# A change to a kernel

A Trainium2 kernel in raw Bass. Each change is traced through the code before it is run; then its result is given, and at the end why.

## The inputs

From the reference program:

~~~python
kernel_name = 'mk_decoder_postln_d1_seqx_r8_7aa371'
~~~

The reference program's inputs, by name, type and shape:

~~~text
x: float32 [2, 256, 256]
ctx_512: float32 [2, 512, 64]
L0_attn_Wq_down: float32 [64, 256]
L0_attn_bq_down: float32 [64]
L0_attn_Wkv_down: float32 [64, 256]
L0_attn_bkv_down: float32 [64]
L0_attn_Wq_up: float32 [128, 64]
L0_attn_bq_up: float32 [128]
L0_attn_Wk_up: float32 [128, 64]
L0_attn_bk_up: float32 [128]
L0_attn_Wv_up: float32 [256, 64]
L0_attn_bv_up: float32 [256]
L0_attn_Wo: float32 [256, 256]
L0_attn_bo: float32 [256]
L0_xattn_Wq: float32 [2048, 256]
L0_xattn_w_kc_q: float32 [16, 128, 192]
L0_xattn_w_kc_kv: float32 [16, 128, 64]
L0_xattn_W_qr: float32 [16, 192, 64]
L0_xattn_W_kr: float32 [16, 64, 64]
L0_xattn_Wo: float32 [256, 2048]
L0_ffn_gate: float32 [8, 256]
L0_ffn_expert_bias: float32 [8]
L0_ffn_w1: float32 [8, 128, 256]
L0_ffn_w2: float32 [8, 256, 128]
L0_ffn_w3: float32 [8, 128, 256]
L0_ffn_shared_w1: float32 [128, 256]
L0_ffn_shared_w2: float32 [256, 128]
L0_ffn_shared_w3: float32 [128, 256]
~~~

## The kernel

This version passes the check below. Parts that the changes do not touch are left out, as marked.

~~~python
from contextlib import ExitStack
import concourse.bass as bass
from concourse import mybir
F32 = mybir.dt.float32
F32R = mybir.dt.float32r
BF16 = mybir.dt.bfloat16
ACT = mybir.ActivationFunctionType
ALU = mybir.AluOpType
AX = mybir.AxisListType
P = 128
D = 256
T = 512
NT = T // P
SEQ = 256
NH = 16
HD = 16
NQUAD = NH // 4
NPAIR = NH // 2
LK = 512
DC = 64
NKC = LK // P
# ... lines 22 to 24 left out
NUNIT = 2 * NPAIR
NGRP = 2 * NQUAD
ALAG = 3
LAG = 2
NQ = 2 * LAG + 1
def decoder_layer(nc, x, ctx, Wq_down, bq_down, Wkv_down, bkv_down, Wq_up, bq_up, Wk_up, bk_up, Wv_up,
# ... lines 31 to 33 left out
    with stack:
        def sb(name, shape, dt=F32, scope=stack):
            return scope.enter_context(nc.sbuf_tensor(name, shape, dt))
        def sem(name):
            return stack.enter_context(nc.semaphore(name))
# ... lines 39 to 50 left out
        probs = sb("probs", [P, 2, NKC, 512])
# ... lines 52 to 63 left out
        kv_dup = sb("kv_dup", [P, 2 * NKC, 2, DC])
        KA = sb("KA", [P, 2 * LK], F32R)
# ... lines 66 to 68 left out
        mv = sb("mv", [P, 3, NT, 2])
        rstd = sb("rstd", [P, 3, NT, 2])
        early = ExitStack()
        ca = ExitStack()
        dense = sb("dense", [P, 2, 2, T], scope=ca)
        dhi = sb("dhi", [P, 2, 2, T], F32R, scope=ca)
        dlo = sb("dlo", [P, 2, 2, T], F32R, scope=ca)
        rc = sb("rc", [P, T], scope=ca)
# ... lines 77 to 91 stand in the diff
        wqr1 = sb("wqr1", [P, NPAIR, DC], scope=early)
        wo = sb("wo", [P, 2, NH * P], scope=early)
        wckv = sb("wckv", [P, NH, DC], scope=early)
        C_sb = sb("C_sb", [P, 3, D], scope=early)
        D_sb = sb("D_sb", [P, D], scope=early)
        WoT_sb = sb("WoT_sb", [P, 2, D], scope=early)
        wkrT = sb("wkrT", [P, NPAIR, P], scope=early)
        WoP_nat = sb("WoP_nat", [P, 2, NH, 32], scope=early)
        kv_scope = ExitStack()
        kv_raw = sb("kv_raw", [P, 2 * NKC, DC], scope=kv_scope)
        kvc_sb = sb("kvc_sb", [P, NKC, DC], scope=kv_scope)
        kvs_sb = sb("kvs_sb", [P, NKC, DC], scope=kv_scope)
        kv_tmp = sb("kv_tmp", [P, 2 * NKC, DC], scope=kv_scope)
        kv_scope.close()
        QS = sb("QS", [P, NPAIR, T], F32R, scope=early)
        KS = sb("KS", [P, NPAIR, T], F32R, scope=early)
        wkr = sb("wkr", [P, NPAIR, P], scope=early)
        bo_row = sb("bo_row", [P, D], scope=early)
        bv_row = sb("bv_row", [P, D], scope=early)
        bias_d = sb("bias_d", [P, 1], scope=early)
        bias_u = sb("bias_u", [P, 4], scope=early)
        early.close()
# ... lines 114 to 142 left out
        before = sb("before", [P, NE, NE], scope=late)
# ... lines 144 to 147 left out
        ps = stack.enter_context(nc.psum_tensor("ps", [P, 8, 512], F32))
        ld_x = sem("ld_x")
        ld_down = sem("ld_down")
        ld_up = sem("ld_up")
        ld_wos = sem("ld_wos")
        ld_bias = sem("ld_bias")
        ld_rope = sem("ld_rope")
        ld_bv = sem("ld_bv")
        ld_bo = sem("ld_bo")
# ... lines 157 to 162 stand in the diff
        zeros_ready = sem("zeros_ready")
        ones_ready = sem("ones_ready")
        xT_ps = sem("xT_ps")
        xT_act = sem("xT_act")
        xT_dve = sem("xT_dve")
        wd_ps = sem("wd_ps")
        wd_sb = sem("wd_sb")
# ... lines 170 to 179 left out
        half_sb = sem("half_sb")
        rot_tmp = sem("rot_tmp")
        rot_sb = sem("rot_sb")
        v_ps = sem("v_ps")
        v_sb = sem("v_sb")
        v_init = sem("v_init")
        hi_sb = sem("hi_sb")
        lo_sb = sem("lo_sb")
        scratch_w = [sem(f"scratch_w{h}") for h in range(2)]
# ... lines 189 to 191 left out
        mhi_sb = sem("mhi_sb")
        msplit_sb = sem("msplit_sb")
        mT_ps = sem("mT_ps")
        mT_sb = sem("mT_sb")
        m_ld = [sem(f"m_ld{i}") for i in range(NGRP)]
        exp_ps = sem("exp_ps")
        exp_sb = sem("exp_sb")
# ... lines 199 to 204 stand in the diff
        C_out = sem("C_out")
        D_ps = sem("D_ps")
        D_out = sem("D_out")
        M_ps = sem("M_ps")
        M_out = sem("M_out")
        WoT_ps = sem("WoT_ps")
        WoT_out = sem("WoT_out")
# ... lines 212 to 215 left out
        kvT_sb = sem("kvT_sb")
        kvT_lo = sem("kvT_lo")
# ... lines 218 to 265 left out
        wo_view = xWo.rearrange("(c p) n -> p c n", p=P)
        @block.sync
        def _(sp):
            sp.dma_start(x_nat[:], x_rows).then_inc(ld_x, 16)
            sp.dma_start(wd_nat[0:DC, :], Wkv_down).then_inc(ld_down, 16)
            sp.dma_start(wd_nat[DC:P, :], Wq_down).then_inc(ld_down, 16)
            sp.dma_start(wu_nat[:, 0:DC], Wk_up).then_inc(ld_up, 16)
            sp.dma_start(wu_nat[:, DC:P], Wq_up).then_inc(ld_up, 16)
            sp.dma_start(wv_nat[:], Wv_up.rearrange("(c p) l -> p c l", p=P)).then_inc(ld_up, 16)
# ... lines 275 to 302 stand in the diff
                    sp.dma_start(scratch[half, kq, :, 0:HD, :], dhi[:, kq, half, :].bitcast(F32)).then_inc(scratch_w[half], 16)
                    sp.wait_ge(lo_sb, 2 * half + kq + 1)
                    sp.dma_start(scratch[half, kq, :, HD:, :], dlo[:, kq, half, :].bitcast(F32)).then_inc(scratch_w[half], 16)
            def heads_in(half):
                sp.wait_ge(scratch_w[half], 64)
                if half == 0:
                    sp.wait_ge(ones_ready, 1)
                    sp.wait_ge(kv_rot, 10)
                for par in range(2):
                    k_rows, q_rows = (scratch[half, kq].rearrange("(p two) r t -> two r p t", two=2)[par] for kq in range(2))
                    r0, slots = 64 * par, slice(4 * half, 4 * half + 4)
# ... lines 314 to 326 stand in the diff
            products_1(1)
            products_2(1)
            for i in range(NGRP):
                b, g = i // NQUAD, i % NQUAD
                if i in (1, 3):
                    products_1(2 + i // 2)
                    products_2(2 + i // 2)
# ... lines 334 to 341 left out
            sp.wait_ge(exp_sb, 4 * NGRP)
# ... lines 343 to 353 left out
        def _(pool):
# ... lines 355 to 375 left out
            for b in range(2):
                bs = slice(NKC * b, NKC * b + NKC)
# ... lines 378 to 410 left out
            pool.wait_ge(exp_sb, 4 * NGRP)
# ... lines 412 to 421 left out
            for n in range(NUNIT + LAG - 1):
                m = n - LAG
                if m >= 0:
                    s = m % 2
                    pool.wait_ge(xexp_sb, NKC * m + 2)
# ... lines 427 to 429 left out
                    for kc in range(2, NKC):
                        pool.wait_ge(xexp_sb, NKC * m + kc + 1)
# ... lines 432 to 434 left out
                    reciprocal_root(0, n - 1)
                if n == NPAIR + LAG + 2:
                    reciprocal_root(1, 0)
                if n == NPAIR + LAG + 3:
                    reciprocal_root(1, 1)
            reciprocal_root(1, 2)
            reciprocal_root(1, 3)
            for t in range(NT):
                reciprocal_root(2, t)
        STEPS = 5
        PRE = 5
        def up_bank(q):
            return 4 + q % 3
        def scaled_bank(q):
            return (6, 7)[q % 2] if q < NE else (7, 1)[q % 2]
        def v_bank(t):
            return (4, 0)[t // 2]
        def query_bank(n):
            return 5 if n == 1 else 6
        @block.tensor
        def _(pe):
# ... lines 456 to 480 left out
            for kq in range(2):
                rows = slice(DC * kq, DC * kq + DC)
# ... lines 483 to 487 left out
            pe.wait_ge(half_sb, 1)
            for t in range(NT):
                mm = pe.matmul(ps[:, v_bank(t), (t % 2) * D:(t % 2) * D + D], lat[0:DC, t * P:(t + 1) * P], WvT[:],
                               start=True, stop=True)
            mm.then_inc(v_ps, 1)
            def attn_max(i, j):
                b, g = i // NQUAD, i % NQUAD
# ... lines 495 to 501 stand in the diff
                if n >= 2:
                    pe.wait_ge(max_sb, n - 1)
                for k in range(2):
                    h = 4 * g + hp + 2 * k
                    r0 = 64 * (h % 2)
                    mm = pe.matmul(ps[:, n % 2, k * SEQ:(k + 1) * SEQ], QS[r0:r0 + KROWS, h // 2, t * P:(t + 1) * P],
                                   KS[r0:r0 + KROWS, h // 2, b * SEQ:(b + 1) * SEQ], start=True, stop=True)
                mm.then_inc(max_ps, 1)
            def attn_maxT(i):
                pe.wait_ge(msplit_sb, i + 1)
                pe.wait_ge(WoT_out, sum(1 for k in range(min(PRE + 4 * i + 6, STEPS * NPAIR)) if k % STEPS == 1))
                for u in range(2):
                    mm = pe.transpose(ps[0:8, 7, u * P:(u + 1) * P],
                                      msplit[:, i % 2, u, :, :].rearrange("p h s -> p (h s)"), ident[:])
                mm.then_inc(mT_ps, 1)
            def attn_exp(i, j):
                b, g = i // NQUAD, i % NQUAD
                h = 4 * g + j
                n = 4 * i + j
                r0 = 64 * (h % 2)
                if j == 0:
                    pe.wait_ge(m_ld[i], 64)
                if n == 0:
                    pe.wait_ge(wop_sb, 1)
                if n >= 2:
                    pe.wait_ge(exp_sb, n - 1)
                for kc in range(2):
                    mm = pe.matmul(ps[:, 2 + n % 2, kc * SEQ:(kc + 1) * SEQ],
                                   KS[r0:r0 + KROWS + 2, h // 2, b * SEQ + kc * P:b * SEQ + (kc + 1) * P],
                                   QS[r0:r0 + KROWS + 2, h // 2, b * SEQ:(b + 1) * SEQ], start=True, stop=True)
                mm.then_inc(exp_ps, 1)
            def attn_pv(i):
# ... lines 534 to 540 stand in the diff
                                       probs[:, i % 2, hh, kc * SEQ:(kc + 1) * SEQ], start=(kc == 0), stop=(kc == 1),
                                       tile_position=(0, 32 * hh))
                mm.then_inc(pv_done, 1)
            def attn_sum(i):
                b, g = i // NQUAD, i % NQUAD
                if i == 0:
                    pe.wait_ge(consts, 8)
                pe.wait_ge(ct_sb, i + 1)
                pe.matmul(ps[:, 4, SEQ:2 * SEQ], sel[:], CT[:, g, b * SEQ:(b + 1) * SEQ], start=True, stop=True).then_inc(sum_ps, 1)
            def attn_proj(t, o, gs):
                pe.wait_ge(cn_sb, NQUAD * (t // 2 + 1))
                for g in gs:
                    mm = pe.matmul(o, CN[:, g, t * P:(t + 1) * P], WoPT[:, g, :], start=(g == 0), stop=(g == NQUAD - 1))
                if NQUAD - 1 in gs:
                    mm.then_inc(proj_ps[0], 1)
            def normed_T(k, src, t, bank_no):
                pe.wait_ge(norm_sb[k], t + 1)
                for c in range(2):
                    mm = pe.transpose(ps[:, bank_no, c * P:(c + 1) * P], src[:, t, c * P:(c + 1) * P], ident[:])
# ... lines 560 to 575 stand in the diff
                mm.then_inc(wkr_ps, 1)
            def padded_wo_T():
                pe.wait_ge(wkr_sb, 1)
                pe.wait_ge(wop_pad, 2)
                for g in range(4):
                    for c in range(2):
                        mm = pe.transpose(ps[:, 2 + g // 2, (g % 2) * D + c * P:(g % 2) * D + (c + 1) * P],
                                          WoP_nat[:, c, 4 * g:4 * g + 4, :].rearrange("p h r -> p (h r)"), ident[:])
                mm.then_inc(wop_ps, 1)
            def step_C(p):
# ... lines 586 to 588 left out
                    pe.wait_ge(M_out, p)
                    pe.wait_ge(U_out, p)
                    pe.wait_ge(D_out, p)
                for k in range(2):
                    pe.matmul(ps[:, 5, k * D:(k + 1) * D], wcq[:, 2 * p + k, 0:P], wq[:, 2 * p + k, :], start=True, stop=True)
                for k in range(2):
                    mm = pe.matmul(ps[DC * k:DC * k + DC, 6, 0:D], wcq[:, 2 * p + k, P:192], wq[:, 2 * p + k, :],
                                   start=True, stop=True)
# ... lines 597 to 603 stand in the diff
                    pe.wait_ge(mT_sb, min(NGRP, (STEPS * p - 1 - PRE) // 4))
                for k in range(2):
                    for c in range(2):
                        mm = pe.transpose(ps[:, 7, k * D + c * P:k * D + (c + 1) * P],
                                          wo[:, c, (2 * p + k) * P:(2 * p + k + 1) * P], ident[:])
# ... lines 609 to 615 stand in the diff
                    pe.matmul(o, wqr0[:, 2 * p + k, :], C_sb[:, k, :], start=True, stop=False)
                    mm = pe.matmul(o, wqr1[DC * k:DC * k + DC, p, :], C_sb[DC * k:DC * k + DC, 2, :], start=False, stop=True)
                mm.then_inc(D_ps, 1)
            def step_U(p):
                pe.wait_ge(WoT_out, p + 1)
                for k in range(2):
                    mm = pe.matmul(ps[DC * k:DC * k + DC, 5, 0:D], wckv[:, 2 * p + k, :], WoT_sb[:, k, :],
# ... lines 623 to 640 left out
            for k in range(PRE):
                step(k)
            for i in range(NGRP + ALAG - 1):
                for j in range(4):
                    if i < NGRP:
# ... lines 646 to 648 left out
                    if i >= ALAG:
                        attn_exp(i - ALAG, j)
                    if i >= ALAG + 2 and j == 0:
                        attn_sum(i - ALAG - 2)
                    if i >= ALAG + 1 and j == 2:
                        attn_pv(i - ALAG - 1)
                    if i == NGRP and j >= 2:
                        if j == 2:
                            pe.wait_ge(max_sb, 4 * NGRP)
                        attn_proj(j - 2, ps[:, j - 2, 0:D], range(NQUAD))
                    if i == NGRP + 1 and j >= 2:
                        normed_T(0, x1, j - 2, j - 2)
                    k = PRE + 4 * i + j
                    if k < STEPS * NPAIR:
                        step(k)
                    if 1 <= i <= NGRP and j == 1:
# ... lines 665 to 680 left out
            def xmax(n, r):
# ... lines 682 to 690 left out
                q = slice(qt * P, qt * P + P)
                o = bank(u % 2)
                pe.matmul(o, QA[:, s, hh, q], KA[:, b * LK:(b + 1) * LK], start=True, stop=False)
                pe.matmul(o, QB[0:DC, s, hh, q], KB[0:DC, b * LK:(b + 1) * LK],
                          start=False, stop=True).then_inc(xmax_ps, 1)
            def xmaxT(n):
                pe.wait_ge(xmsplit_sb, n + 1)
                pe.wait_ge(qlo_sb, 2 * min(NUNIT, n + 3))
# ... lines 699 to 704 left out
            def xexp(n, kc):
                b = n // NPAIR
                u = NKC * n + kc
# ... lines 708 to 710 left out
                if u == 0:
                    pe.wait_ge(exp_sb, 4 * NGRP)
# ... lines 713 to 716 left out
                pe.matmul(o, KA[:, k0:k0 + P], QA[:, s, :, :], start=True, stop=False)
                pe.matmul(o, KB[:, k0:k0 + P], QB[:, s, :, :], start=False, stop=True).then_inc(xexp_ps, 1)
            def xsum(n):
                if n == NUNIT - 1:
                    pe.wait_ge(xlast_sb, NKC - 1)
                else:
                    pe.wait_ge(xadd_sb, 3 * n + 3)
                for hh in range(2):
                    mm = pe.matmul(ps[DC * hh:DC * hh + DC, 4 + n % 2, SEQ:2 * SEQ], ones64[:],
                                   psums[:, n % 2, hh * SEQ:(hh + 1) * SEQ], start=True, stop=True)
                mm.then_inc(xsum_done, 1)
            def xpv(n, kc):
# ... lines 729 to 735 stand in the diff
                    mm = pe.matmul(ps[DC * hh:DC * hh + DC, 4 + n % 2, 0:SEQ], kv_dup[:, NKC * b + kc, 0, :],
                                   probs[:, n % 2, kc, hh * SEQ:(hh + 1) * SEQ], start=(kc == 0), stop=(kc == NKC - 1))
                if kc == NKC - 1:
                    mm.then_inc(xpv_done, 1)
            def expert_weights(e):
                if e == 0:
                    pe.wait_ge(nT_sb[0], NT)
# ... lines 743 to 767 left out
            def out_proj(t, p):
# ... lines 769 to 774 left out
                if t >= 2 and p == 0:
                    pe.wait_ge(xmax_sb, 4 * NUNIT)
# ... lines 777 to 787 left out
            def scaled_T(b, e):
                q = NE * b + e
                if q == 0:
                    pe.wait_ge(xm_sb, 2 * NUNIT)
# ... lines 792 to 803 left out
            def up(q):
                b, e = q // (NE + 1), q % (NE + 1) - 1
                if q < 2:
                    pe.wait_ge(ctxn_sb, NUNIT - 1 + q)
# ... lines 808 to 821 left out
            def down(q):
                b, e = q // (NE + 1), q % (NE + 1) - 1
                pe.wait_ge(hid_sb, q + 1)
                if q == 0:
                    pe.wait_ge(xexp_sb, NKC * NUNIT)
# ... lines 827 to 829 left out
                        mm = pe.matmul(o, hsh[:, b, u * P:(u + 1) * P], sw2T[:], start=(u == 0), stop=False,
                                       skip_group_check=True)
                    else:
                        mm = pe.matmul(o, hid[:, q % 3, u * P:(u + 1) * P], w2T[:, e, :], start=False,
                                       stop=(e == NE - 1), skip_group_check=True)
                mm.then_inc(down_done, 1)
            query(0)
# ... lines 837 to 852 stand in the diff
                        if n == 3 and r == 0:
                            pe.wait_ge(mT_sb, NGRP)
                            pe.wait_ge(WoT_out, NPAIR)
                        if n == 4 and r == 0:
                            pe.wait_ge(r_sb[0], 3)
                        attn_proj(n - 1, ps[:, 7, 0:D], (2 * r, 2 * r + 1))
                    if n == 5 and r in (1, 3):
# ... lines 860 to 881 left out
                    if n == NUNIT:
                        out_proj(2, r)
                        out_proj(3, r)
                    if n == NUNIT + 1 and r >= 2:
                        out_proj(2, 2 + r)
                        out_proj(3, 2 + r)
                    if n >= NUNIT + 1:
                        scaled_T(0, 4 * (n - NUNIT - 1) + r)
                    if r == 1 and 1 <= n <= NUNIT:
                        xmaxT(n - 1)
                    if r == 3 and n + 2 < NUNIT:
# ... lines 893 to 926 left out
        def _(act):
            a = nc.scalar
            act.wait_ge(xT_ps, 1)
            a.activation(xT[:, 0, :], ps[:, 0, :], ACT.Copy).then_inc(xT_act, 1)
            act.wait_ge(wu_ps, 1)
            a.activation(WuT[:], ps[:, 3, 0:P], ACT.Copy).then_inc(wu_sb, 1)
            a.activation(WvT[:], ps[0:DC, 3, P:3 * P], ACT.Copy).then_inc(wu_sb, 1)
# ... lines 934 to 936 left out
            for kq in range(2):
                act.wait_ge(up_ps, 2 * kq + 1)
                a.activation(dense[:, kq, 0, :], ps[:, 2 * kq, :], ACT.Identity,
                             bias=bias_u[:, 2 * kq:2 * kq + 1]).then_inc(half_sb, 1)
                act.wait_ge(half_sb, kq + 1)
                a.activation(dhi[:, kq, 0, :], dense[:, kq, 0, :], ACT.Copy).then_inc(hi_sb, 1)
            for kq in range(2):
                act.wait_ge(rot_sb, kq + 1)
                a.activation(dhi[:, kq, 1, :], dense[:, kq, 1, :], ACT.Copy).then_inc(hi_sb, 1)
            def attn_exp(i, j):
                n = 4 * i + j
                act.wait_ge(exp_ps, n + 1)
# ... lines 949 to 954 stand in the diff
                    act.wait_ge(D_ps, p)
                a.activation(C_sb[:].rearrange("p a b -> p (a b)"),
                             ps[:, 5:7, :].rearrange("p a b -> p (a b)")[:, 0:3 * D], ACT.Copy).then_inc(C_out, 1)
            def step_WoT(p):
                act.wait_ge(WoT_ps, p + 1)
                if p >= 1:
                    act.wait_ge(U_ps, p)
                a.activation(WoT_sb[:].rearrange("p a b -> p (a b)"), ps[:, 7, :], ACT.Copy).then_inc(WoT_out, 1)
            def step_D(p):
# ... lines 964 to 966 left out
                a.activation(D_sb[:], ps[:, 6, D:2 * D], ACT.Copy).then_inc(D_out, 1)
            def step_U(p):
                act.wait_ge(U_ps, p + 1)
                a.activation(U_sb[:, p, :], ps[:, 5, 0:D], ACT.Copy).then_inc(U_out, 1)
            def step_M(p):
                act.wait_ge(M_ps, p + 1)
                a.activation(M_sb[:, :, p, :], ps[:, 5, D:2 * D].rearrange("p (c m) -> p c m", c=2), ACT.Copy).then_inc(M_out, 1)
            steps = [step_C, step_WoT, step_D, step_U, step_M]
            def attn_ct(i):
                b, g = i // NQUAD, i % NQUAD
                act.wait_ge(pv_done, i + 1)
                a.activation(CT[:, g, b * SEQ:(b + 1) * SEQ], ps[:, 4, 0:SEQ], ACT.Copy).then_inc(ct_sb, 1)
            def normed_T(k, dst, t, bank_no):
                act.wait_ge(nT_ps[k], t + 1)
                a.activation(dst[:, :, t * P:(t + 1) * P], ps[:, bank_no, 0:D].rearrange("p (c q) -> p c q", c=2),
                             ACT.Copy).then_inc(nT_sb[k], 1)
            def step(k):
                if k == 4:
                    act.wait_ge(wkr_ps, 1)
                    a.activation(wkrT[:].rearrange("p a b -> p (a b)"), ps[:, 2:4, :].rearrange("p a b -> p (a b)"),
                                 ACT.Copy).then_inc(wkr_sb, 1)
# ... lines 988 to 994 stand in the diff
            for k in range(PRE):
                step(k)
            for i in range(NGRP + ALAG - 1):
# ... lines 998 to 1003 stand in the diff
                        normed_T(0, x1T, j - 2, j - 2)
                    k = PRE + 4 * i + j
                    if k < STEPS * NPAIR:
# ... lines 1007 to 1012 stand in the diff
            def query_hi(n):
                act.wait_ge(q_ps, n + 1)
                for rows in range(2):
                    for hh in range(2):
                        h = slice(DC * hh, DC * hh + DC)
                        o = h if rows == 0 else slice(DC * (1 - hh), DC * (1 - hh) + DC)
                        a.activation(QA[o, n % NQ, hh, :], ps[h, query_bank(n), 0:SEQ], ACT.Copy).then_inc(qhi_sb, 1)
            def xexp(n, kc):
                u = NKC * n + kc
# ... lines 1022 to 1026 left out
            def expert_weights(e):
                act.wait_ge(ew_ps, e + 1)
                o = ps[:, 7, :].bitcast(BF16)
                a.activation(w13T[:, e, :, :, :].rearrange("p a b c -> p (a b c)"), o[:, 0:4 * P], ACT.Copy).then_inc(ew_sb, 1)
                a.activation(w2T[:, e, :], o[:, 4 * P:6 * P], ACT.Copy).then_inc(ew_sb, 1)
            def shared_weights(r):
                act.wait_ge(shw_ps, r + 1)
                if r < 2:
                    a.activation(sw13T[:, r].rearrange("p b c -> p (b c)"), ps[:, 7, 0:SEQ], ACT.Copy).then_inc(shw_sb, 1)
                elif r == 2:
                    a.activation(sw2T[:], ps[:, 7, 0:SEQ], ACT.Copy).then_inc(shw_sb, 1)
                else:
                    a.activation(gateT[:].rearrange("p a b -> p (a b)"), ps[:, 7, 0:2 * NE], ACT.Copy).then_inc(shw_sb, 1)
# ... lines 1040 to 1043 left out
            def scaled_T(q):
                act.wait_ge(xeT_ps, q + 1)
                a.activation(xe[:, q // NE, q % NE].rearrange("p c q -> p (c q)"),
                             ps[:, scaled_bank(q), 0:SEQ].bitcast(BF16), ACT.Copy).then_inc(xe_sb, 1)
# ... lines 1048 to 1052 left out
            def maxima_rows(n):
                act.wait_ge(xmT_ps, n + 1)
                for hh in range(2):
                    a.activation(QB[DC:DC + 4, n % NQ, hh, :], ps[0:4, 6, 0:SEQ], ACT.Copy,
                                 scale=own_rows[0:4, hh:hh + 1]).then_inc(xm_sb, 1)
            act.wait_ge(mask_set, 3)
            query_hi(0)
            query_hi(1)
            for n in range(NUNIT + LAG + 1):
                for r in range(4):
                    if LAG <= n < NUNIT + LAG:
# ... lines 1064 to 1069 stand in the diff
                        normed_T(0, x1T, 2 + r // 2, 7)
                    if r == 1 and 1 <= n <= NUNIT:
                        maxima_rows(n - 1)
                    if r == 3 and n + 2 < NUNIT:
                        query_hi(n + 2)
                    if n in (6, 7, 8, 9) and r % 2 == 0:
                        expert_weights(2 * (n - 6) + r // 2)
                    if n == NE + 2:
# ... lines 1078 to 1084 left out
                    if n >= NUNIT + 1:
                        scaled_T(4 * (n - NUNIT - 1) + r)
# ... lines 1087 to 1101 left out
        def _(dve):
# ... lines 1103 to 1111 left out
            for kq in range(2):
# ... lines 1113 to 1117 left out
                v.scalar_tensor_tensor(out=rtmp[:, 0, :], in0=ps[:, 2 * kq + 1, :], scalar=bias_u[:, 2 * kq + 1:2 * kq + 2],
                                       in1=rs[:], op0=ALU.add, op1=ALU.mult).then_inc(rot_tmp, 1)
                v.tensor_tensor(rtmp[:, 1, :], dense[:, kq, 0, :], rc[:], ALU.mult).then_inc(rot_tmp, 1)
                dve.wait_ge(rot_tmp, 2 * kq + 2)
# ... lines 1122 to 1125 left out
            dve.wait_ge(v_ps, 1)
            dve.wait_ge(ld_bv, 16)
            dve.wait_ge(v_init, 3)
            for tt in range(2):
                for k in range(2):
                    ins = v.tensor_tensor(V1[:, 2 * tt + k, :, 0:HD],
                                          ps[:, v_bank(2 * tt), k * D:(k + 1) * D].rearrange("p (h r) -> p h r", r=HD),
# ... lines 1133 to 1146 stand in the diff
            def norm_stats(k, t, src, base):
                if k < 2:
                    dve.wait_ge(proj_ps[k], t + 1)
                else:
                    dve.wait_ge(down_done, (NE + 1) * (t // 2 + 1))
                v.tensor_tensor(resid[:, t, :], src, base[:, t, :], ALU.add).then_inc(r_sb[k], 1)
                dve.wait_ge(r_sb[k], t + 1)
# ... lines 1154 to 1160 left out
            for i in range(NGRP + ALAG - 1):
                if i == NGRP + 1:
                    for t in range(2):
                        norm_apply(0, t, x1)
                for j in range(4):
                    if i < NGRP:
# ... lines 1167 to 1171 left out
                        v.tensor_reduce(mneg[:, i % 2, u, hp:4:2],
# ... lines 1173 to 1177 left out
                    if i >= ALAG + 2 and j == 0:
                        attn_norm(i - ALAG - 2)
                if i < NGRP:
# ... lines 1181 to 1183 left out
                    v.tensor_copy(mhi[:, i % 2], mneg[:, i % 2]).then_inc(mhi_sb, 1)
                    dve.wait_ge(mhi_sb, i + 1)
                    v.tensor_copy(msplit[:, i % 2, :, :, 0], mhi[:, i % 2].bitcast(F32))
                    v.tensor_tensor(msplit[:, i % 2, :, :, 1], mneg[:, i % 2], mhi[:, i % 2].bitcast(F32),
                                    ALU.subtract).then_inc(msplit_sb, 1)
                if i == NGRP:
# ... lines 1190 to 1192 left out
            def query_lo(n):
                for hh in range(2):
                    dve.wait_ge(qhi_sb, 4 * n + 4)
                    h = slice(DC * hh, DC * hh + DC)
# ... lines 1197 to 1213 left out
            def xrecip(n):
# ... lines 1215 to 1218 left out
                v.reciprocal(xrcp[:, n % 2, :], ps[:, 4 + n % 2, SEQ:2 * SEQ]).then_inc(xrcp_sb, 1)
# ... lines 1220 to 1224 left out
            def routing(b):
                ts = slice(2 * b, 2 * b + 2)
# ... lines 1227 to 1232 left out
                v.reciprocal(gsc[:, 1, ts], gsc[:, 0, ts]).then_inc(route[b], 1)
# ... lines 1234 to 1259 left out
            for n in range(NUNIT + LAG + 2):
                if n == NPAIR + LAG + 2:
                    norm_stats(1, 0, ps[:, 7, 0:SEQ], x1)
                if n == NPAIR + LAG + 3:
                    norm_apply(1, 0, x2)
                    norm_stats(1, 1, ps[:, 7, 0:SEQ], x1)
                if n == NPAIR + LAG + 4:
                    norm_apply(1, 1, x2)
                if n == NPAIR + LAG + 5:
# ... lines 1269 to 1276 stand in the diff
                    xrecip(n - LAG - 2)
                if n < NUNIT:
                    xmax(n, 1)
                if n >= LAG + 2:
# ... lines 1281 to 1286 stand in the diff
                    norm_stats(0, n - 1, ps[:, 7, 0:D], x_nat)
                if n + 2 < NUNIT:
                    query_lo(n + 2)
                if n == NUNIT:
                    for e in range(NE):
                        scaled(0, e)
                if n == NUNIT + 1:
                    for kc in range(1, NKC):
                        dve.wait_ge(xexp_sb, NKC * (NUNIT - 1) + kc + 1)
                        if kc == 1:
                            dve.wait_ge(xsum_done, NUNIT - 2)
                        else:
                            dve.wait_ge(xlast_sb, kc - 1)
                        s = (NUNIT - 1) % 2
# ... lines 1301 to 1340 left out
def rotary_tables():
# ... lines 1342 to 1352 left out
    rows = lambda a: np.ascontiguousarray(a.reshape(NKC, P, DC).transpose(1, 0, 2))
# ... lines 1354 to 1368 left out
~~~

## The check

Each version is built for the chip and then run in the instruction-level simulator with its race detector on. The run must end, and the outputs must be finite and agree with the reference within bounds. A version can fail by a data race, a semaphore race, a deadlock, NaN or inf, wrong values, a read of memory that it has not written, or a refusal by the build. The simulator fills memory that was never written with NaN and refuses most reads of bytes that still belong to an earlier tile. The race detector takes semaphore waits and drains, with what follows from them, as order. Queue order serves between TensorE's matmuls and transposes, except in the row-tile case below; on another engine it does not order a compute instruction's write after an earlier compute instruction's read, whatever the distance. It also counts as data races, when nothing orders them, two engines on one PSUM bank and 32-partition quadrant, reads included; two matmuls from different row tiles of one tiling mode into one bank and quadrant; and two Pool instructions in which different Q7 cores both read or both write the same 16 partitions, the cores being counted from each operand's start partition. A wait on an engine's compute instruction covers its earlier compute instructions. Most reads of SBUF or PSUM bytes last written under another tensor's name are refused, padding included.

## Change 1, to the kernel above

~~~diff
--- before.py
+++ after.py
@@ -77,15 +77,16 @@
         ca.close()
         CT = sb("CT", [P, NQUAD, T], scope=early)
         CN = sb("CN", [P, NQUAD, T], scope=early)
+        sums = sb("sums", [P, SEQ], scope=early)
         rcp = sb("rcp", [P, SEQ], scope=early)
-        mneg = sb("mneg", [P, 2, 2, 4], scope=early)
-        mhi = sb("mhi", [P, 2, 2, 4], F32R, scope=early)
-        msplit = sb("msplit", [P, 2, 2, 4, 2], scope=early)
         mT = sb("mT", [8, 2, SEQ], F32R, scope=early)
         pad = sb("pad", [P, 4 * 2 * T - 2 * NQUAD * T + 2 * 2 * T + T - 3 * SEQ], scope=early)
         V1 = sb("V1", [P, NT, NH, 32], scope=early)
         WoPT = sb("WoPT", [P, 4, D], scope=early)
         sel = sb("sel", [P, P], scope=early)
+        mneg = sb("mneg", [P, 2, 2, 4], scope=early)
+        mhi = sb("mhi", [P, 2, 2, 4], F32R, scope=early)
+        msplit = sb("msplit", [P, 2, 2, 4, 2], scope=early)
         wq = sb("wq", [P, NH, D], scope=early)
         wcq = sb("wcq", [P, NH, 192], scope=early)
         wqr0 = sb("wqr0", [P, NH, DC], scope=early)
@@ -157,6 +158,7 @@
         ld_kv = sem("ld_kv")
         ld_wkr = sem("ld_wkr")
         ld_wc = [sem(f"ld_wc{g}") for g in range(4)]
+        ld_wo = [sem(f"ld_wo{g}") for g in range(4)]
         ld_wg = [sem(f"ld_wg{g}") for g in range(4)]
         consts = sem("consts")
         mask_set = sem("mask_set")
@@ -199,6 +201,7 @@
         pv_done = sem("pv_done")
         ct_sb = sem("ct_sb")
         sum_ps = sem("sum_ps")
+        sums_sb = sem("sums_sb")
         rcp_sb = sem("rcp_sb")
         cn_sb = sem("cn_sb")
         C_ps = sem("C_ps")
@@ -275,28 +278,37 @@
             bd = bkv_down.rearrange("(p a) -> p a", a=1)
             sp.dma_start(bias_d[0:DC, :], bd).then_inc(ld_bias, 16)
             sp.dma_start(bias_d[DC:P, :], bq_down.rearrange("(p a) -> p a", a=1)).then_inc(ld_bias, 16)
-            def products_1(g):
+            def load_wq(g):
                 hs = slice(4 * g, 4 * g + 4)
                 sp.dma_start(wq[:, hs, :], xWq.rearrange("(h k) i -> k h i", k=P)[:, hs, :]).then_inc(ld_wc[g], 16)
+            def load_wcq(g):
+                hs = slice(4 * g, 4 * g + 4)
                 sp.dma_start(wcq[:, hs, :], w_kc_q.rearrange("h k q -> k h q")[:, hs, :]).then_inc(ld_wc[g], 16)
+            def load_wo(g):
+                sp.dma_start(wo[:, :, 512 * g:512 * g + 512], wo_view[:, :, 512 * g:512 * g + 512]).then_inc(ld_wo[g], 16)
+            def products_1(g):
+                load_wq(g)
+                load_wcq(g)
+                load_wo(g)
             def products_2(g):
                 hs, pairs = slice(4 * g, 4 * g + 4), slice(2 * g, 2 * g + 2)
-                sp.dma_start(wo[:, :, 512 * g:512 * g + 512], wo_view[:, :, 512 * g:512 * g + 512]).then_inc(ld_wg[g], 16)
                 sp.dma_start(wqr0[:, hs, :], W_qr[hs, 0:P, :].rearrange("h q r -> q h r")).then_inc(ld_wg[g], 16)
                 qr = W_qr[:, P:192, :].rearrange("(p two) q r -> two q p r", two=2)
                 for k in range(2):
                     sp.dma_start(wqr1[DC * k:DC * k + DC, pairs, :], qr[k][:, pairs, :]).then_inc(ld_wg[g], 16)
                 sp.dma_start(wckv[:, hs, :], w_kc_kv.rearrange("h k d -> k h d")[:, hs, :]).then_inc(ld_wg[g], 16)
+            load_wq(0)
             for k, bias in enumerate([bk_up, bq_up]):
                 v = bias.rearrange("(p a) -> p a", a=1)
                 sp.dma_start(bias_u[:, 2 * k:2 * k + 1], v).then_inc(ld_bias, 16)
                 sp.dma_start(bias_u[0:DC, 2 * k + 1:2 * k + 2], v[DC:P]).then_inc(ld_bias, 16)
                 sp.dma_start(bias_u[DC:P, 2 * k + 1:2 * k + 2], v[0:DC]).then_inc(ld_bias, 16)
+                if k == 0:
+                    load_wcq(0)
             sp.dma_start(rs[:], rope_s).then_inc(ld_rope, 16)
             sp.dma_start(rc[:], rope_c).then_inc(ld_rope, 16)
-            products_1(0)
+            load_wo(0)
             sp.dma_start(bv_row[:], bv_up.rearrange("(a n) -> a n", a=1).broadcast_to([P, D])).then_inc(ld_bv, 16)
-            products_2(0)
             def heads_out(half):
                 for kq in range(2):
                     sp.wait_ge(hi_sb, 2 * half + kq + 1)
@@ -314,13 +326,14 @@
                     for dst, src in [(KS[r0:r0 + HD], k_rows[0:HD]), (KS[r0 + HD:r0 + KROWS], k_rows),
                                      (QS[r0:r0 + 2 * HD], q_rows), (QS[r0 + 2 * HD:r0 + KROWS], q_rows[0:HD])]:
                         sp.dma_start(dst[:, slots, :].bitcast(F32), src).then_inc(stack_ld[half], 16)
+            products_2(0)
             heads_out(0)
-            heads_out(1)
-            heads_in(0)
             sp.wait_ge(zeros_ready, 1)
             kr = W_kr.rearrange("(p two) d r -> two d p r", two=2)
             sp.dma_start(wkr[0:DC, :, 0:DC], kr[0]).then_inc(ld_wkr, 16)
             sp.dma_start(wkr[DC:P, :, DC:P], kr[1]).then_inc(ld_wkr, 16)
+            heads_in(0)
+            heads_out(1)
             heads_in(1)
             sp.dma_start(wos_nat[:], Wo.rearrange("(c p) n -> p c n", p=P)).then_inc(ld_wos, 16)
             sp.dma_start(bo_row[:], bo.rearrange("(a n) -> a n", a=1).broadcast_to([P, D])).then_inc(ld_bo, 16)
@@ -495,7 +508,9 @@
                 t, hp = 2 * b + j // 2, j % 2
                 n = 4 * i + j
                 if n == 0:
-                    pe.wait_ge(kvT_sb, 2)
+                    pe.wait_ge(v_sb, 2)
+                if n == 1:
+                    pe.wait_ge(kvT_sb, 1)
                     pe.wait_ge(kvT_lo, 1)
                 if j == 0 and i < NQUAD and g % 2 == 0:
                     pe.wait_ge(stack_ld[g // 2], 8 * 16)
@@ -534,7 +549,7 @@
                 b, g = i // NQUAD, i % NQUAD
                 pe.wait_ge(exp_sb, 4 * i + 4)
                 if i >= 1:
-                    pe.wait_ge(rcp_sb, i)
+                    pe.wait_ge(sums_sb, i)
                 for kc in range(2):
                     for hh in range(4):
                         mm = pe.matmul(ps[32 * hh:32 * hh + 32, 4, 0:SEQ], V1[:, 2 * b + kc, 4 * g + hh, :],
@@ -560,16 +575,16 @@
                 mm.then_inc(nT_ps[k], 1)
             def context_T():
                 pe.wait_ge(kv_rot, 10)
-                pe.wait_ge(v_sb, 2)
-                pe.wait_ge(half_sb, 1)
-                pe.wait_ge(rot_tmp, 2)
+                pe.wait_ge(half_sb, 2)
+                pe.wait_ge(rot_tmp, 1)
                 for j in range(2 * NKC):
-                    mm = pe.transpose(ps[:, j // NKC, (j % NKC) * P:(j % NKC + 1) * P],
+                    mm = pe.transpose(ps[:, 1 + j // NKC, (j % NKC) * P:(j % NKC + 1) * P],
                                       kv_dup[:, j, :, :].rearrange("p s d -> p (s d)"), ident[:])
                 mm.then_inc(kvT_ps, 1)
             def wkr_T():
                 pe.wait_ge(ld_wkr, 32)
-                pe.wait_ge(half_sb, 2)
+                pe.wait_ge(kvT_sb, 1)
+                pe.wait_ge(kvT_lo, 1)
                 pe.wait_ge(rot_tmp, 4)
                 for p in range(NPAIR):
                     mm = pe.transpose(ps[:, 2 + p // 4, (p % 4) * P:(p % 4 + 1) * P], wkr[:, p, :], ident[:])
@@ -597,7 +612,7 @@
                 mm.then_inc(C_ps, 1)
             def step_WoT(p):
                 if p % 2 == 0:
-                    pe.wait_ge(ld_wg[p // 2], 80)
+                    pe.wait_ge(ld_wo[p // 2], 16)
                 if p >= 1:
                     pe.wait_ge(WoT_out, p)
                 if STEPS * p + 1 - PRE >= 6:
@@ -609,7 +624,7 @@
                 mm.then_inc(WoT_ps, 1)
             def step_D(p):
                 if p % 2 == 0:
-                    pe.wait_ge(ld_wg[p // 2], 80)
+                    pe.wait_ge(ld_wg[p // 2], 64)
                 pe.wait_ge(C_out, p + 1)
                 for k in range(2):
                     o = ps[DC * k:DC * k + DC, 6, D:2 * D]
@@ -729,7 +744,7 @@
                 b = n // NPAIR
                 pe.wait_ge(xexp_sb, NKC * n + kc + 1)
                 if kc == 0 and n < 2:
-                    pe.wait_ge(rcp_sb, NGRP)
+                    pe.wait_ge(sums_sb, NGRP)
                 if kc == 0 and n >= 2:
                     pe.wait_ge(ctxn_sb, n - 1)
                 for hh in range(2):
@@ -837,16 +852,16 @@
             query(1)
             for n in range(NUNIT + LAG + 1):
                 for r in range(4):
+                    if n == 0:
+                        attn_exp(NGRP - 1, r)
+                    if n < 3 and r == 0:
+                        attn_sum(NGRP - 3 + n)
                     if n < NUNIT:
                         xmax(n, r)
                     if n >= LAG + 1:
                         xpv(n - LAG - 1, r)
                     if LAG <= n < NUNIT + LAG:
                         xexp(n - LAG, r)
-                    if n == 0:
-                        attn_exp(NGRP - 1, r)
-                    if n < 3 and r == 0:
-                        attn_sum(NGRP - 3 + n)
                     if n < 2 and r == 2:
                         attn_pv(NGRP - 2 + n)
                     if n in (3, 4) and r < 2:
@@ -949,6 +964,11 @@
                 if j == 0 and i >= 2:
                     act.wait_ge(pv_done, i - 1)
                 a.activation(probs[:, i % 2, j, :], ps[:, 2 + n % 2, :], ACT.Exp, scale=0.25).then_inc(exp_sb, 1)
+            def attn_sums_out(i):
+                act.wait_ge(sum_ps, i + 1)
+                if i >= 1:
+                    act.wait_ge(rcp_sb, i)
+                a.activation(sums[:], ps[:, 4, SEQ:2 * SEQ], ACT.Copy).then_inc(sums_sb, 1)
             def step_C(p):
                 act.wait_ge(C_ps, p + 1)
                 if p >= 1:
@@ -988,7 +1008,7 @@
                 steps[k % STEPS](k // STEPS)
                 if k == 1:
                     act.wait_ge(kvT_ps, 1)
-                    a.activation(KA[:], ps[:, 0:2, :].rearrange("p a b -> p (a b)"), ACT.Copy).then_inc(kvT_sb, 1)
+                    a.activation(KA[:], ps[:, 1:3, :].rearrange("p a b -> p (a b)"), ACT.Copy).then_inc(kvT_sb, 1)
                     act.wait_ge(ones_ready, 2)
                     act.wait_ge(kvT_sb, 1)
                     a.activation(KB[0:DC, :], KA[0:DC, :].bitcast(F32), ACT.Copy).then_inc(kvT_sb, 1)
@@ -998,6 +1018,8 @@
                 for j in range(4):
                     if i >= ALAG:
                         attn_exp(i - ALAG, j)
+                    if i >= ALAG + 2 and j == 0:
+                        attn_sums_out(i - ALAG - 2)
                     if i >= ALAG + 1 and j == 2:
                         attn_ct(i - ALAG - 1)
                     if i == NGRP + 1 and j >= 2:
@@ -1007,6 +1029,8 @@
                         step(k)
                     if 1 <= i <= NGRP and j == 1:
                         act.wait_ge(mT_ps, i)
+                        if i == 1:
+                            act.wait_ge(scratch_w[1], 64)
                         if i >= 3:
                             act.wait_ge(m_ld[i - 3], 64)
                         a.activation(mT[:, (i - 1) % 2, :], ps[0:8, 7, 0:SEQ], ACT.Copy).then_inc(mT_sb, 1)
@@ -1064,6 +1088,8 @@
                         xexp(n - LAG, r)
                     if n == 0:
                         attn_exp(NGRP - 1, r)
+                    if n < 3 and r == 0:
+                        attn_sums_out(NGRP - 3 + n)
                     if n < 2 and r == 2:
                         attn_ct(NGRP - 2 + n)
                     if n == 5 and r in (1, 3):
@@ -1133,14 +1159,14 @@
                                           bv_row[:].rearrange("p (h r) -> p h r", r=HD), ALU.add)
                 ins.then_inc(v_sb, 1)
             dve.wait_ge(kvT_sb, 1)
-            v.tensor_tensor(KA[DC:P, :], ps[DC:P, 0:2, :].rearrange("p a b -> p (a b)"), KA[DC:P, :].bitcast(F32),
+            v.tensor_tensor(KA[DC:P, :], ps[DC:P, 1:3, :].rearrange("p a b -> p (a b)"), KA[DC:P, :].bitcast(F32),
                             ALU.subtract).then_inc(kvT_lo, 1)
             def attn_norm(i):
                 b, g = i // NQUAD, i % NQUAD
-                dve.wait_ge(sum_ps, i + 1)
+                dve.wait_ge(sums_sb, i + 1)
                 if i >= 1:
                     dve.wait_ge(cn_sb, i)
-                v.reciprocal(rcp[:], ps[:, 4, SEQ:2 * SEQ]).then_inc(rcp_sb, 1)
+                v.reciprocal(rcp[:], sums[:]).then_inc(rcp_sb, 1)
                 dve.wait_ge(rcp_sb, i + 1)
                 c = slice(b * SEQ, (b + 1) * SEQ)
                 v.tensor_tensor(CN[:, g, c], CT[:, g, c], rcp[:], ALU.mult).then_inc(cn_sb, 1)
@@ -1269,8 +1295,6 @@
                     routing(0)
                 if n < NUNIT:
                     xmax(n, 0)
-                if n < 3:
-                    attn_norm(NGRP - 3 + n)
                 if n in (4, 5):
                     norm_apply(0, n - 2, x1)
                 if n >= LAG + 2:
@@ -1281,6 +1305,9 @@
                     xnorm(n - LAG - 2)
                 if n < NUNIT:
                     xmax(n, 2)
+                if n < 3:
+                    attn_norm(NGRP - 3 + n)
+                if n < NUNIT:
                     xmax(n, 3)
                     xmax_split(n)
                 if n in (3, 4):
~~~

### Trace

1. Hunks in order.
 - SBUF: new `sums` (1024 B) before `rcp`; `mneg`, `mhi`, `msplit` (64+64+128 B) move behind `sel`.
 - Semaphores: `ld_wo[4]` and `sums_sb` added.
 - SP loads: `products_1` split into three; `wo` moves from `ld_wg` to `ld_wo`; group 0 loads are spread out.
 - SP order: `products_2(0)`, `heads_out(0)`, the `wkr` loads, `heads_in(0)`, `heads_out(1)`, `heads_in(1)`.
 - PE `attn_max`: n=0 waits `v_sb` 2; n=1 waits `kvT_sb` 1 and `kvT_lo` 1.
 - PE `attn_pv`, `xpv`: `rcp_sb` becomes `sums_sb`.
 - `context_T`: banks 0,1 become 1,2, waits `half_sb` 2 and `rot_tmp` 1. `wkr_T`: `half_sb` 2 becomes `kvT_sb` 1 and `kvT_lo` 1.
 - `step_WoT` waits `ld_wo` 16; `step_D` waits `ld_wg` 64.
 - PE second loop: `attn_exp`, `attn_sum` ahead of `xmax`.
 - ACT: `attn_sums_out`; KA copy from banks 1:3; `scratch_w[1]` wait before the first mT copy.
 - DVE: KA low part from banks 1:3; `attn_norm` reads `sums`; second-loop `attn_norm` moves after `xmax(n, 2)`.

2. Overlay sizes. The `ca` scope is dense 8192, dhi 8192, dlo 8192, rc 2048: 26624 B. The early scope begins at the same base: CT 8192 over dense, CN 8192 over dhi, sums at dlo bytes 0-1023, rcp 1024-2047, mT 2048-4095, then pad. The pad is 4096-4096+2048+512-768 = 1792 elements, 7168 B. Its end is at 27648 B, past 26624, so V1 and everything later stays clear of `ca`. The moved mneg group is therefore no longer on dlo, and DVE can write it without waiting for the head copies. Growth of the whole scope is 1024 B; the total cannot be formed. Lines 114 to 142, with most of the `late` layout, are left out.

3. Is mT written over dlo while the store DMA still reads it? mT covers dlo[:, 0, 1, :], half 1. ACT at i=1 executes `act.wait_ge(scratch_w[1], 64)`: `heads_out(1)` issues four DMAs of 16, so 64 means all have completed. SP issues them after `sp.wait_ge(scratch_w[0], 64)` in `heads_in(0)`, so half 0 is finished too. That one wait orders the later ACT writes of CT (i=4) and sums (i=5); DVE's rcp and CN follow `sums_sb`.

4. Can SP stall? `heads_out(0)` needs hi_sb 1, 2 and lo_sb 1, 2. `heads_in(0)` needs scratch_w[0] 64, ones_ready, kv_rot 10. `heads_out(1)` needs hi_sb 3, 4, raised by ACT after `rot_sb`, before any step. Nothing printed makes these depend on `stack_ld`. QS overlies the kv scratch (6144 B within its 16384), and `heads_in(0)` still waits kv_rot 10; wkr lies behind QS and KS, so its earlier load touches none of that scratch.

5. Load counts. `ld_wc[g]` still gets wq and wcq, 32. `ld_wo[g]` gets one DMA, 16. `ld_wg[g]` gets wqr0, two wqr1, wckv: 64, matching `step_D`. `step_U` reads wckv after `step_D` of the same pair on PE. Group 0: wq, wcq (at k == 0 of the bias loop), wo, then `products_2(0)`, each once. Groups 1 to 3 get wo through `products_1`.

6. Banks of `context_T`. Bank 1 was read by the DVE instruction on `ps[:, 2 * kq + 1, :]` with kq=0, which raises rot_tmp to 1. Bank 2 was read by ACT with kq=1, half_sb 2. Both are waited. Bank 0 holds v tiles 2 and 3, which DVE reads until v_sb 2; `context_T` no longer writes there, and `attn_max` n=0, the next user, waits v_sb 2. ACT and DVE both read banks 1:3 for KA; DVE first waits kvT_sb 1, which comes after ACT's read.

7. Bank 1 next goes to `attn_max` n=1, after kvT_sb 1 and kvT_lo 1. Bank 2 next goes to `wkr_T`, after the same two; bank 3 is covered by rot_tmp 4, kept. Would `wkr_T` deadlock? ACT raises kvT_sb after `step_WoT(0)` at k=1, and takes wkr_ps only at k=4. The PE call site, in lines 623 to 640, is left out; the printed ACT order fits a call after step 1.

8. The dropped wait on kvT_sb 2 also covered the KB write. PE reads KB first in `xmax`, after `attn_exp` waits on exp_sb. ACT raises exp_sb after the KB copy, and a wait on an engine's compute instruction covers its earlier compute ones. Closed by `pe.wait_ge(exp_sb, n - 1)`.

9. Bank 4, group i. PE pv(i) waits sums_sb i; ACT copies CT, raising ct_sb i+1; PE sum(i) waits that; ACT copies sums after sum_ps i+1; pv(i+1) waits sums_sb i+1. PE and ACT alternate and DVE no longer touches the bank. The Trainium skill's PSUM page states that two engines in one bank and quadrant at once is an error, reads included; this chain excludes it. sums is overwritten only after rcp_sb i, meaning DVE's reciprocal of the previous group has read it; rcp is overwritten after cn_sb i.

10. First-loop trips. i=5, j=0: PE max(5,0), exp(2,0), sum(0), with ct_sb 1 from ACT at i=4, j=2; ACT exp(2,0), sums_out(0); DVE max, norm(0). i=9: sum(4), sums_out(4) with rcp_sb 4 from i=8, norm(4). No wait points forward.

11. Second loop. n=0: PE exp(7,0), sum(5) with ct_sb 6 from i=9; ACT sums_out(5) with rcp_sb 5. DVE norm(5) sits after xmax(0,2); PE reaches r=2 needing, of DVE's work in this loop, only earlier maxima. PE pv(6) needs sums_sb 6, from ACT at r=0. n=1: ACT sums_out(6) needs rcp_sb 6, from norm(5) at n=0; PE pv(7) needs sums_sb 7. n=2: PE sum(7), xmax(2,0), xexp(0,0); ACT xexp(0,0), then sums_out(7) with rcp_sb 7 from n=1. DVE norm(7) follows xmax(2,2) and raises cn_sb 8 before PE's `attn_proj` at n=3. `xpv(0)` at n=3 waits sums_sb 8, so ACT is out of bank 4.

12. Did dropping rcp_sb from PE remove another order? `attn_proj` carries cn_sb 4 or 8, which follows every reciprocal concerned. probs reuse: ACT has waited pv_done 7 and 8 in `attn_ct` before xexp(0) and xexp(1) write their slots.

13. Operands: ACT Copy from PSUM to fp32 SBUF and DVE reciprocal SBUF to SBUF are ordinary forms; `sums` is fully written by ACT under its own name before DVE reads it.

14. Remaining doubt: V1, WoPT and sel shift by 768 B and what follows mneg by 1024 B against an unprinted `late` layout. SP and Pool wait exp_sb 32, by which point mneg is dead, but sel and V1 are still in use. The printed lines show no overlap.

15. No fault follows from the printed lines. The riskiest new access is ACT's mT and sums writing over dlo, closed by `act.wait_ge(scratch_w[1], 64)`; the expected result is a pass, with the late overlay as the residual risk.

Verdict before the run: it passes the check (chance of passing: 77 in 100).

### Result

The version passed the check.

## Why change 1 passed

A near version failed with a data race:

~~~text
RaceCondition: Single-core race (core 0)
WRITE(mT) without proper synchronization with prior op READ(dlo) that updates scratch_w1 to 32, but this WRITE only waited on scratch_w1 >= 0. The prior op is SDMA packets on HWDGE queue of SP (qSPDynamicHW) engines 0,1,2,3,4,5,6,7 (#39 on engine 0).
Prior Instruction I-101 :  SP DMACopy wait:S[lo_sb]>=3 out=[dt.float32@head_scratch_set+270336:[[16384, 8], [512, 16], [1, 512]]] in=[dt.float32@dlo_set+512:[[2048, 128], [1, 1], [1, 512]]] queue=qSPDynamicHW mode=Copy oob_is_err=True cce_op=AluOpType.bypass single_packet=False ant_dge_precooked=False  update:S[scratch_w1]+=16
[cut]
~~~

From that version to this one (the hunks that bear on the fault; 19 others are left out):

~~~diff
--- before.py
+++ after.py
@@ -78,8 +78,6 @@
         CT = sb("CT", [P, NQUAD, T], scope=early)
         CN = sb("CN", [P, NQUAD, T], scope=early)
+        sums = sb("sums", [P, SEQ], scope=early)
         rcp = sb("rcp", [P, SEQ], scope=early)
-        mneg = sb("mneg", [P, 2, 2, 4], scope=early)
-        mhi = sb("mhi", [P, 2, 2, 4], F32R, scope=early)
-        msplit = sb("msplit", [P, 2, 2, 4, 2], scope=early)
         mT = sb("mT", [8, 2, SEQ], F32R, scope=early)
         pad = sb("pad", [P, 4 * 2 * T - 2 * NQUAD * T + 2 * 2 * T + T - 3 * SEQ], scope=early)
@@ -315,11 +327,11 @@
                                      (QS[r0:r0 + 2 * HD], q_rows), (QS[r0 + 2 * HD:r0 + KROWS], q_rows[0:HD])]:
                         sp.dma_start(dst[:, slots, :].bitcast(F32), src).then_inc(stack_ld[half], 16)
+            products_2(0)
             heads_out(0)
-            products_2(0)
-            heads_in(0)
             sp.wait_ge(zeros_ready, 1)
             kr = W_kr.rearrange("(p two) d r -> two d p r", two=2)
             sp.dma_start(wkr[0:DC, :, 0:DC], kr[0]).then_inc(ld_wkr, 16)
             sp.dma_start(wkr[DC:P, :, DC:P], kr[1]).then_inc(ld_wkr, 16)
+            heads_in(0)
             heads_out(1)
             heads_in(1)
@@ -1009,4 +1030,6 @@
                     if 1 <= i <= NGRP and j == 1:
                         act.wait_ge(mT_ps, i)
+                        if i == 1:
+                            act.wait_ge(scratch_w[1], 64)
                         if i >= 3:
                             act.wait_ge(m_ld[i - 3], 64)
~~~

The risk is ACT's first `mT` copy. `mT` occupies bytes 2048 to 4095 of the old `dlo` space, which is `dlo[:, 0, 1, :]`, still the source of a store in `heads_out(1)`. The change moves `heads_out(1)` behind `heads_in(0)`, so the `stack_ld[0]` wait in `attn_max` no longer follows those stores. `if i == 1: act.wait_ge(scratch_w[1], 64)` closes this: four stores of 16 each, all complete.

The near version also has `heads_out(1)` after `heads_in(0)`, without that wait. Its message names WRITE(mT) against READ(dlo) and says the write waited on scratch_w1 >= 0. I-101 waits lo_sb >= 3 and reads at dlo offset 512 elements, so it is kq 0, half 1, the store that brings the semaphore to 32. There `mT` stood at bytes 1280 to 3327, which also overlaps.

The starting kernel had the same overlap and no such wait. There `heads_out(1)` was issued before `heads_in(0)`. Likely the ordered semaphore writes, which the Trainium skill's DMA page says land after every earlier write of that SDMA engine, carried the order through `stack_ld[0]`.

The deciding rule, from the message: ACT's write needs a wait that covers the store's read.

On a chip. No chip run of this version is shown, and a pass in the simulator leaves that open.

The trace in hindsight. The forecast was right. Step 3 decided it: it placed `mT` on half 1 of `dlo`, counted four stores to 64, and quoted the closing wait. Recounted: the pad of 7168 B ending at 27648 B, the 768 B and 1024 B shifts, the `ld_wc`, `ld_wo` and `ld_wg` totals of 32, 16 and 64, and the trips of `sums_sb`, `rcp_sb` and `cn_sb`. Step 7 on the `wkr_T` call site and step 14 on the `late` overlay rested on left-out lines. The pass settles both for the checker: no deadlock there, and no overlap that it refuses. Step 3 did not say what had ordered the same overlap before the reorder.

To carry over. When stores out of a reused SBUF region are moved behind the loads whose semaphore used to follow them, find the first new write to those bytes and check that its engine's waits, with what follows from them, cover the full count of those stores.
